# A change to a kernel

A Trainium2 kernel in raw Bass. Each change is traced through the code before it is run; then its result is given, and at the end why.

## The inputs

From the reference program:

~~~python
kernel_name = 'mk_gnn_preln_d1_gnn_r8_5aa3b3'
~~~

The reference program's inputs, by name, type and shape:

~~~text
x: float32 [6250, 128]
src: int32 [100000]
dst: int32 [100000]
edge_attr_128: float32 [100000, 128]
L0_gnn_ni_w: float32 [128, 128]
L0_gnn_ni_b: float32 [128]
L0_gnn_nj_w: float32 [128, 128]
L0_gnn_nj_b: float32 [128]
L0_gnn_e_w: float32 [128, 128]
L0_gnn_e_b: float32 [128]
L0_gnn_attn_proj: float32 [8, 16]
L0_gnn_msg_w: float32 [128, 256]
L0_gnn_msg_b: float32 [128]
L0_gnn_out_w: float32 [128, 128]
L0_gnn_out_b: float32 [128]
~~~

## The kernel

This version passes the check below. Parts that the changes do not touch are left out, as marked.

~~~python
from contextlib import ExitStack
import concourse.bass as bass
from concourse import mybir
from concourse.alu_op_type import AluOpType as ALU
F32 = mybir.dt.float32
BF16 = mybir.dt.bfloat16
I32 = mybir.dt.int32
ACT = mybir.ActivationFunctionType
AX = mybir.AxisListType
ds = bass.ds
P = 128
J = 4
GROUP = P * J
K = 2
Q = J // K
U = 2
R = 4
# ... lines 18 to 24 left out
        self.N, self.E, self.D, self.H = n_nodes, n_edges, dim, heads
        self.HD = dim // heads
        self.NT = -(-n_nodes // (P * U)) * U
# ... lines 28 to 30 left out
        self.EG = -(-full // R) * R
        self.WHOLE = n_edges // GROUP
        self.REST = n_edges - self.WHOLE * GROUP
        self.EC = self.EG * J
# ... lines 35 to 39 left out
        self.ROW = 2 * self.HALF
# ... lines 41 to 51 left out
class Chain:
    def __init__(self, engine, sem):
        self.engine, self.sem, self.n = engine, sem, 0
    def then(self, instruction):
        self.n += 1
        instruction.then_inc(self.sem, 1)
        self.engine.wait_ge(self.sem, self.n)
def gnn_kernel(nc, x, src, dst, edge_attr, w_node, w_edge, w_out, ni_b, nj_b, e_b, msg_b, out_b,
               attn, out):
    N, D = x.shape
    E = src.shape[0]
    H = 8
    pl = Plan(N, E, D, H)
    with ExitStack() as whole:
        def sb(name, shape, dt=F32):
            return whole.enter_context(nc.sbuf_tensor(name, shape, dt))
        t = Tensors(nc)
        t.x, t.src, t.dst, t.edge_attr, t.out = x, src, dst, edge_attr, out
        t.w_node_d, t.w_edge_d, t.w_out_d, t.attn_d, t.out_b_d = w_node, w_edge, w_out, attn, out_b
        t.ni_b, t.nj_b, t.e_b, t.msg_b = ni_b, nj_b, e_b, msg_b
        t.bm = nc.dram_tensor("dst_table", [pl.NT * P, 2 * D], F32).ap()
        t.rows = nc.dram_tensor("sorted_rows", [E + K * P, pl.ROW], F32).ap()
# ... lines 74 to 76 left out
        t.psum = whole.enter_context(nc.psum_tensor("psum", [P, 8, 512], F32))
# ... lines 78 to 81 left out
        t.hot = t.shared[:, 0:pl.EC * pl.NT // 2].bitcast(BF16).rearrange(
            "p (c b) -> p c b", b=pl.NT)
        t.logits = t.shared[:, 0:pl.ST * H]
        t.tile_max = t.shared[:, pl.ST * H:2 * pl.ST * H].rearrange("p (h t) -> p h t", h=H)
        t.node_max = t.shared[:, 2 * pl.ST * H:3 * pl.ST * H].rearrange("p (h t) -> p h t", h=H)
        t.below = t.shared[:, pl.ST * H:2 * pl.ST * H]
        t.masked = t.shared[:, 2 * pl.ST * H:3 * pl.ST * H]
# ... lines 89 to 99 stand in the diff
        t.unit_row = sb("unit_row", [1, pl.SU], I32)
        t.rel = sb("rel", [P, pl.ST])
        t.top = sb("top", [P, H])
        t.wide = sb("wide", [1, 1], I32)
        t.w_edge = sb("w_edge", [P, 2 * D])
# ... lines 105 to 123 left out
def repeat(engine, n, body):
    body(0)
    with engine.Fori(1, n) as i:
        body(i)
# ... lines 128 to 134 stand in the diff
                if u >= lag:
                    step(i, u - lag)
                elif not opening:
                    step(i - 1, u - lag + R)
    body(0, True)
    body(1, False)
    with engine.Fori(2, n) as i:
        body(i, False)
    for u in range(R):
        for lag, step in steps:
            if u < lag:
                step(n - 1, u - lag + R)
def held(engine, register, i, k):
    if isinstance(i, int):
        return i + k
    engine.reg_add(register, i, k)
    return engine.snap(register)
def over(ap, n):
    return ap.unsqueeze(2).to_broadcast([ap.shape[0], ap.shape[1], n])
def under(ap, n):
    return ap.unsqueeze(1).to_broadcast([ap.shape[0], n, ap.shape[1]])
def tables(nc, pl, t):
    D, NT = pl.D, pl.NT
    META = pl.EG // 2
    with ExitStack() as ctx:
        def sb(name, shape, dt=F32):
            return ctx.enter_context(nc.sbuf_tensor(name, shape, dt))
        def sem(name):
            return t.semaphore(name)
# ... lines 164 to 174 left out
        bm_out = sb("bm_out", [P, U, 2 * D])
        meta_i = sb("meta_i", [META, 2, 2, GROUP], I32)
        meta_f = sb("meta_f", [META, 2, 2, GROUP])
        src_f = sb("src_f", [P, pl.EC])
# ... lines 179 to 185 stand in the diff
        meta_loaded = sem("meta_loaded")
        weights_loaded = sem("weights_loaded")
        bias_loaded = sem("bias_loaded")
        consts_ready = sem("consts_ready")
# ... lines 190 to 201 left out
        turned = [sem(f"turned{u}") for u in range(U)]
# ... lines 203 to 208 left out
        turn_ps = [t.psum[:, u, 0:D] for u in range(U)]
# ... lines 210 to 212 left out
        with nc.Block() as block:
            @block.sync
            def _(sp):
# ... lines 216 to 218 left out
                for k, ids in enumerate((t.src, t.dst)):
                    sp.dma_start(meta_i[0:whole0, k, 0, :], ids[0:whole0 * GROUP].rearrange(
                        "(g c) -> g c", c=GROUP)).then_inc(meta_loaded, 16)
                    sp.dma_start(meta_i[0:whole1, k, 1, :],
                                 ids[whole0 * GROUP:pl.WHOLE * GROUP].rearrange(
                                     "(g c) -> g c", c=GROUP)).then_inc(meta_loaded, 16)
# ... lines 225 to 233 left out
                def body(i):
                    for u in range(U):
                        sp.wait_ge(bm_ready[u], i + 1)
                        sp.dma_start(t.bm[ds((i * U + u) * P, P), :],
                                     bm_out[:, u, :]).then_inc(bm_stored[u], 16)
# ... lines 239 to 243 left out
            def _(pool):
                chain = Chain(pool, pool_chain)
                nc.gpsimd.memset(meta_i[:, 0, :, :], NT * P).then_inc(cleared, 1)
                nc.gpsimd.memset(meta_i[:, 1, :, :], 0).then_inc(cleared, 1)
                nc.gpsimd.memset(xs[:, pl.WHOLE_N:NT, :], 0.0).then_inc(cleared, 1)
                nc.gpsimd.memset(zero_row[:, :], 0.0).then_inc(cleared, 1)
                chain.then(nc.gpsimd.memset(t.ones[:, :], 1.0))
# ... lines 251 to 259 stand in the diff
                                        pattern=[[1, P]], compare_op=ALU.is_gt, fill=0.0, base=0,
                                        channel_multiplier=-1).then_inc(consts_ready, 1)
            @block.scalar
            def _(act):
                act.dma_start(w_node[:, :], t.w_node_d).then_inc(weights_loaded, 16)
                act.dma_start(t.w_edge[:, :], t.w_edge_d).then_inc(weights_loaded, 16)
# ... lines 266 to 276 left out
                def body(i):
                    for u in range(U):
                        act.wait_ge(turned[u], i + 1)
                        wait_used(act, projected[u], i)
                        nc.scalar.activation(h_t[:, u, :], turn_ps[u],
                                             ACT.Relu).then_inc(h_ready[u], 1)
# ... lines 283 to 285 left out
            def _(pe):
                pe.wait_ge(consts_ready, 1)
                pe.wait_ge(meta_cast, 1)
                for k in range(2):
                    for half in range(2):
                        for j in range(J):
                            last = nc.tensor.transpose(meta_ps[2 * k + half][:, j, :],
                                                       meta_f[:, k, half, j:GROUP:J],
                                                       t.ident[0:META, 0:META])
                        last.then_inc(meta_turned, 1)
                pe.wait_ge(weights_loaded, 16 * 5)
                def body(i):
                    for u in range(U):
                        pe.wait_ge(normed_ready[u], i + 1)
                        wait_used(pe, h_ready[u], i)
                        nc.tensor.transpose(turn_ps[u], normed[:, u, :],
                                            t.ident[:, :]).then_inc(turned[u], 1)
                    for u in range(U):
                        pe.wait_ge(h_ready[u], i + 1)
                        wait_used(pe, bm_ready[u], i)
                        nc.tensor.matmul(proj_ps[u], h_t[:, u, :], w_node[:, :],
                                         start=True, stop=True).then_inc(projected[u], 1)
                repeat(pe, NT // U, body)
            @block.vector
            def _(dve):
# ... lines 311 to 318 left out
                def body(i):
                    after = held(dve, reg, i, 1)
# ... lines 321 to 324 left out
                    for u in range(U):
                        dve.wait_ge(x_loaded, 32)
                        dve.wait_ge(stats_ready[u], after)
# ... lines 328 to 334 left out
                for k in range(2):
                    for half in range(2):
                        dve.wait_ge(meta_turned, 2 * k + half + 1)
                        to = (src_f if k == 0 else t.dst_i)[:, 0:pl.EC].rearrange(
                            "p (g j) -> p j g", j=J)[:, :, half * META:(half + 1) * META]
                        last = nc.vector.tensor_copy(to, meta_ps[2 * k + half])
# ... lines 341 to 354 left out
                def body(i):
                    for u in range(U):
                        it = i * U + u
                        wait_used(dve, turned[u], i)
                        nc.vector.tensor_scalar(normed[:, u, :], t.nodes_flat[:, ds(it * pl.WM, D)],
                                                mean_var[:, ds(it * 2, 1)], rstd[:, ds(it, 1)],
                                                ALU.subtract, ALU.mult).then_inc(normed_ready[u], 1)
                    for u in range(U):
# ... lines 363 to 365 left out
                        nc.vector.tensor_tensor(t.node_a[:, ds(it * D, D)], proj_ps[u][:, 0:D],
                                                bias[:, 0:D], ALU.add)
                        nc.vector.tensor_tensor(bm_out[:, u, :], proj_ps[u][:, D:3 * D],
                                                bias[:, D:3 * D], ALU.add).then_inc(bm_ready[u], 1)
                repeat(dve, NT // U, body)
                dve.wait_ge(consts_ready, 1)
                step = pl.EC // 8
# ... lines 373 to 379 stand in the diff
    CH = 8
    with ExitStack() as ctx:
        def sb(name, shape, dt=F32):
            return ctx.enter_context(nc.sbuf_tensor(name, shape, dt))
        def sem(name):
            return t.semaphore(name)
        count = sb("count", [P, NT])
        units_i = sb("units_i", [P, NT], I32)
# ... lines 388 to 394 left out
        first_unit = sb("first_unit", [P, C])
        first_row = sb("first_row", [P, C])
        row = sb("row", [P, C])
        row_i = sb("row_i", [P, C], I32)
# ... lines 399 to 404 stand in the diff
        found = sem("units_found")
        stored = sem("units_stored")
        loaded = sem("units_loaded")
        hist = t.psum[:, 0, 0:CH * NT]
        with nc.Block() as block:
            @block.tensor
            def _(pe):
                rhs = t.hot[:, :, :].rearrange("p c b -> p (c b)")
                n = pl.EC // CH
                nc.tensor.matmul(hist, t.ones_bf[:, :], rhs[:, 0:CH * NT], start=True, stop=False)
                with pe.Fori(1, n - 1) as i:
                    nc.tensor.matmul(hist, t.ones_bf[:, :], rhs[:, ds(i * (CH * NT), CH * NT)],
# ... lines 417 to 422 stand in the diff
                               allow_small_or_imprecise_dtypes=True).then_inc(ids_ready, 1)
            @block.vector
# ... lines 425 to 430 stand in the diff
                chain.then(v.tensor_scalar(units[:, :], count[:, :], float(P * K - 1), None, ALU.add))
                chain.then(v.tensor_copy(units_i[:, :], units[:, :]))
                chain.then(v.tensor_scalar(units_i[:, :], units_i[:, :], (P * K).bit_length() - 1, None, ALU.arith_shift_right))
                chain.then(v.tensor_copy(units[:, :], units_i[:, :]))
                chain.then(v.tensor_tensor_scan(ends[:, :], t.ones[:, 0:NT], count[:, :], 0.0,
                                                ALU.mult, ALU.add))
                chain.then(v.tensor_tensor(t.start[:, :], ends[:, :], count[:, :], ALU.subtract))
                chain.then(v.tensor_tensor_scan(ends[:, :], t.ones[:, 0:NT], units[:, :], 0.0,
                                                ALU.mult, ALU.add))
                chain.then(v.tensor_tensor(unit_start[:, :], ends[:, :], units[:, :], ALU.subtract))
                dve.wait_ge(ids_ready, 1)
# ... lines 442 to 460 left out
                v.tensor_copy(base[:, :], base[:, :]).then_inc(found, 1)
# ... lines 462 to 465 left out
            def _(sp):
                sp.wait_ge(found, 1)
                with nc.allow_non_contiguous_dma("a few hundred numbers"):
                    for to, of in ((t.unit_row_d, row_i), (t.unit_bucket_d, bucket_i),
                                   (t.unit_base_d, base)):
                        sp.dma_start(to.rearrange("(c p) -> p c", p=P), of[:, :]).then_inc(stored, 16)
# ... lines 472 to 478 left out
def edges(nc, pl, t):
    D, NT, H2 = pl.D, pl.NT, pl.HALF
    N_IT = pl.EG // U
    JN = J * NT
    with ExitStack() as ctx:
        def sb(name, shape, dt=F32):
            return ctx.enter_context(nc.sbuf_tensor(name, shape, dt))
        def sem(name):
            return t.semaphore(name)
        def sems(name):
# ... lines 489 to 494 stand in the diff
        place = sb("place", [P, U, J], I32)
        place_f = sb("place_f", [P, U, J])
        rank = sb("rank", [P, U, JN])
        group_hot = sb("group_hot", [P, U, NT])
# ... lines 499 to 532 stand in the diff
                last_row = pool.to_reg(pl.E - 1)
                regs = [pool.alloc_register(n) for n in ("after", "after2")]
                def gather(i, after, u):
                    pool.wait_ge(rows_cleared, 1)
                    pool.wait_ge(dst_ready[u], after)
                    wait_used(pool, rows_ready[u], i)
                    for j in range(J):
                        nc.gpsimd.indirect_dma_start(
                            out=got[:, u, j * 2 * D:(j + 1) * 2 * D], out_offset=None,
                            in_=t.bm[:, :],
                            in_offset=bass.IndirectOffsetOnAxis(ap=dst_now[:, u, j:j + 1], axis=0),
                            bounds_check=last_node, oob_is_err=False).then_inc(gathered[u], 16)
# ... lines 545 to 550 stand in the diff
                            out=t.rows[:, :],
                            out_offset=bass.IndirectOffsetOnAxis(ap=place[:, u, j:j + 1], axis=0),
# ... lines 553 to 612 stand in the diff
                v.tensor_scalar(before[:, 0, :], t.start[:, :], 1.0 / P, None,
                                ALU.mult).then_inc(before_ready[0], 1)
# ... lines 615 to 653 stand in the diff
        sp.dma_start(to[:, u, q * K * width:(q + 1) * K * width].rearrange("p (k f) -> p k f", k=K),
                     t.rows[ds(row, K * P), first:first + width].rearrange("(p k) f -> p k f", k=K)
                     ).then_inc(loaded[u], 16)
def logits(nc, pl, t):
    D, H, HD, H2 = pl.D, pl.H, pl.HD, pl.HALF
    N_IT = pl.SG // R
    with ExitStack() as ctx:
        def sb(name, shape, dt=F32):
            return ctx.enter_context(nc.sbuf_tensor(name, shape, dt))
        def sems(name):
            return [t.semaphore(f"{name}{u}") for u in range(R)]
        half = sb("half", [P, R, J * H2])
# ... lines 666 to 668 left out
        loaded, rel_ready, one_ready, one_turned, one_t_ready = map(
            sems, ("half_loaded", "rel_ready", "one_ready", "one_turned", "one_t_ready"))
        summed, copied, leaky, scaled, logit_ready = map(
            sems, ("hidden_summed", "hidden_copied", "leaky_ready", "hidden_scaled", "logit_ready"))
        turn_ps = [t.psum[:, u, :] for u in range(R)]
        hid_ps = [t.psum[:, R + u, :] for u in range(R)]
        with nc.Block() as block:
# ... lines 676 to 682 left out
            def _(pe):
                def turn(i, u):
                    pe.wait_ge(one_ready[u], i + 1)
                    wait_used(pe, one_t_ready[u], i)
                    for j in range(J):
                        last = nc.tensor.transpose(turn_ps[u][:, j * P:(j + 1) * P],
                                                   one[:, u, j * P:(j + 1) * P], t.ident[:, :])
                    last.then_inc(one_turned[u], 1)
                def hidden(i, u):
                    pe.wait_ge(one_t_ready[u], i + 1)
                    wait_used(pe, copied[u], i)
                    for j in range(J):
                        if j % K == 0:
                            b = pe.value_load(t.unit_bucket[0:1, ds((i * R + u) * Q + j // K, 1)],
                                              min_val=0, max_val=pl.NT - 1)
                        to = hid_ps[u][:, j * D:(j + 1) * D]
                        nc.tensor.matmul(to, one_t[:, u, j * P:(j + 1) * P],
                                         t.node_a[:, ds(b * D, D)], start=True, stop=False)
                        last = nc.tensor.matmul(to, t.ident[:, :], half[:, u, j * H2:j * H2 + D],
                                                start=False, stop=True)
                    last.then_inc(summed[u], 1)
                staggered(pe, N_IT, [(0, turn), (1, hidden)])
            @block.scalar
            def _(act):
                def copy_one(i, u):
                    act.wait_ge(one_turned[u], i + 1)
                    wait_used(act, summed[u], i)
                    nc.scalar.copy(one_t[:, u, :], turn_ps[u]).then_inc(one_t_ready[u], 1)
# ... lines 711 to 716 left out
            def _(pool):
                def scale(i, u):
                    pool.wait_ge(leaky[u], i + 1)
                    for j in range(J):
                        h = hid[:, u, j * D:(j + 1) * D]
                        last = nc.gpsimd.tensor_tensor(h, h, t.attn[:, :], ALU.mult)
# ... lines 723 to 725 left out
            def _(dve):
                v = nc.vector
                def one_hot(i, u):
                    col = (i * R + u) * J
                    dve.wait_ge(loaded[u], i * (16 * Q) + 16 * Q)
                    v.tensor_tensor(t.rel[:, ds(col, J)], half[:, u, D:J * H2:H2],
                                    t.tile_base[:, ds(col, J)], ALU.subtract).then_inc(rel_ready[u], 1)
                    dve.wait_ge(rel_ready[u], i + 1)
                    wait_used(dve, one_turned[u], i)
                    v.tensor_tensor(one[:, u, :].rearrange("p (j n) -> p j n", j=J),
                                    over(t.rel[:, ds(col, J)], P), under(t.lane[:, :], J),
                                    ALU.is_equal).then_inc(one_ready[u], 1)
# ... lines 738 to 747 left out
def spread_of_logits(nc, pl, t):
    H, ST = pl.H, pl.ST
    with ExitStack() as ctx:
        def sb(name, shape, dt=F32):
            return ctx.enter_context(nc.sbuf_tensor(name, shape, dt))
        def sem(name):
            return t.semaphore(name)
# ... lines 755 to 762 left out
        ends_ready, ends_turned, diag_ready, top_ready, wide_ready = map(
            sem, ("ends_ready", "ends_turned", "diag_ready", "top_ready", "wide_ready"))
        ends_ps = t.psum[0:H, 0, 0:2 * P].rearrange("h (k p) -> h k p", k=2)
# ... lines 766 to 769 left out
        with nc.Block() as block:
            @block.tensor
            def _(pe):
                pe.wait_ge(ends_ready, 1)
                for k in range(2):
                    last = nc.tensor.transpose(ends_ps[:, k, :], ends[:, k, :], t.ident[:, :])
# ... lines 776 to 804 left out
def maxima(nc, pl, t):
    H, ST = pl.H, pl.ST
    with ExitStack() as ctx:
        def sb(name, shape, dt=F32):
            return ctx.enter_context(nc.sbuf_tensor(name, shape, dt))
        def sem(name):
            return t.semaphore(name)
        def sems(name):
# ... lines 813 to 825 left out
        turn_ps = [t.psum[:, 2 * u:2 * u + 2, :] for u in range(U)]
# ... lines 827 to 829 left out
        N_IT = ST // U
        with nc.Block() as block:
            @block.tensor
            def _(pe):
                wide = pe.value_load(t.wide[0:1, 0:1], min_val=0, max_val=1)
                with pe.If(wide):
                    def turn(i):
                        for u in range(U):
                            pe.wait_ge(spread_ready[u], i + 1)
                            wait_used(pe, tile_done[u], i)
                            for h in range(H):
                                last = nc.tensor.transpose(
# ... lines 842 to 859 left out
            def _(act):
                wide = act.value_load(t.wide[0:1, 0:1], min_val=0, max_val=1)
                with act.If(wide):
                    def copy(i):
                        for u in range(U):
                            act.wait_ge(one_turned[u], i + 1)
                            wait_used(act, max_ready[u], i)
                            nc.scalar.copy(one_t[:, u, :], one_ps[u]).then_inc(one_t_ready[u], 1)
# ... lines 868 to 934 left out
def sums(nc, pl, t):
    D, H, HD, H2, WM = pl.D, pl.H, pl.HD, pl.HALF, pl.WM
    N_IT = pl.SG // R
    with ExitStack() as ctx:
        def sb(name, shape, dt=F32):
            return ctx.enter_context(nc.sbuf_tensor(name, shape, dt))
        def sem(name):
            return t.semaphore(name)
# ... lines 943 to 996 left out
                def one_hot(i, u):
                    wait_used(dve, tile_summed[u], i)
                    v.tensor_tensor(one[:, u, :].rearrange("p (j n) -> p j n", j=J),
                                    over(t.rel[:, ds((i * R + u) * J, J)], P),
                                    under(t.lane[:, :], J), ALU.is_equal).then_inc(one_ready[u], 1)
# ... lines 1002 to 1012 left out
def output(nc, pl, t):
    D, H, HD, WM, NT = pl.D, pl.H, pl.HD, pl.WM, pl.NT
    N_IT = NT // U
    with ExitStack() as ctx:
        def sb(name, shape, dt=F32):
            return ctx.enter_context(nc.sbuf_tensor(name, shape, dt))
        def sem(name):
            return t.semaphore(name)
# ... lines 1021 to 1032 left out
        turn_ps = [t.psum[:, u, 0:D] for u in range(U)]
# ... lines 1034 to 1052 left out
                def body(i):
                    for u in range(U):
                        pe.wait_ge(mean_ready[u], i + 1)
                        wait_used(pe, mean_t_ready[u], i)
                        nc.tensor.transpose(turn_ps[u], mean[:, u, :], t.ident[:, :]).then_inc(mean_turned[u], 1)
                    for u in range(U):
                        pe.wait_ge(mean_t_ready[u], i + 1)
                        wait_used(pe, out_ready[u], i)
                        nc.tensor.matmul(proj_ps[u], mean_t[:, u, :], t.w_out[:, :],
                                         start=True, stop=True).then_inc(projected[u], 1)
# ... lines 1063 to 1065 left out
                def body(i):
                    for u in range(U):
                        act.wait_ge(mean_turned[u], i + 1)
                        wait_used(act, projected[u], i)
                        nc.scalar.copy(mean_t[:, u, :], turn_ps[u]).then_inc(mean_t_ready[u], 1)
# ... lines 1071 to 1081 left out
                def body(i):
                    for u in range(U):
                        b = i * U + u
                        wait_used(dve, mean_turned[u], i)
                        v.tensor_tensor(mean[:, u, :].rearrange("p (h d) -> p h d", d=HD),
                                        t.nodes_flat[:, ds(b * WM, D)].rearrange("p (h d) -> p h d", d=HD),
                                        over(inv_flat[:, ds(b * H, H)], HD),
                                        ALU.mult).then_inc(mean_ready[u], 1)
                    for u in range(U):
                        b = i * U + u
                        dve.wait_ge(projected[u], i + 1)
                        v.tensor_tensor(xs[:, ds(b * D, D)], xs[:, ds(b * D, D)], proj_ps[u],
                                        ALU.add).then_inc(out_ready[u], 1)
# ... lines 1095 to 1101 left out
    D = arr("x").shape[1]
# ... lines 1103 to 1120 left out
~~~

## The check

Each version is built for the chip and then run in the instruction-level simulator with its race detector on. The run must end, and the outputs must be finite and agree with the reference within bounds. A version can fail by a data race, a semaphore race, a deadlock, NaN or inf, wrong values, a read of memory that it has not written, or a refusal by the build. The simulator fills memory that was never written with NaN and refuses most reads of bytes that still belong to an earlier tile.

## Change 1, to the kernel above

~~~diff
--- before.py
+++ after.py
@@ -89,11 +89,16 @@
         t.ident = sb("ident", [P, P])
         t.ones = sb("ones", [P, P])
         t.ones_bf = sb("ones_bf", [P, P], BF16)
+        t.ident_bf = sb("ident_bf", [P, P], BF16)
+        t.lane_bf = sb("lane_bf", [P, P], BF16)
         t.before_bf = sb("before_bf", [P, P], BF16)
         t.lane = sb("lane", [P, P])
         t.id1 = sb("id1", [P, pl.EC])
         t.pad_off = sb("pad_off", [P, pl.EC])
         t.dst_i = sb("dst_i", [P, pl.EC + U * J], I32)
+        t.dst_rel = sb("dst_rel", [P, pl.EC], BF16)
+        t.window_base = sb("window_base", [1, pl.EG], I32)
+        t.near = sb("near", [1, 1], I32)
         t.start = sb("start", [P, pl.NT])
         t.tile_base = sb("tile_base", [P, pl.ST])
         t.unit_bucket = sb("unit_bucket", [1, pl.SU], I32)
@@ -128,7 +133,7 @@
 def wait_used(engine, semaphore, value):
     if not (isinstance(value, int) and value == 0):
         engine.wait_ge(semaphore, value)
-def staggered(engine, n, steps):
+def staggered(engine, n, steps, R=R):
     def body(i, opening):
         for u in range(R):
             for lag, step in steps:
@@ -179,7 +184,6 @@
         src_i = sb("src_i", [P, pl.EC], I32)
         hi_i = sb("hi_i", [P, pl.EC], I32)
         hi_bf = sb("hi_bf", [P, pl.EC], BF16)
-        lane_bf = sb("lane_bf", [P, P], BF16)
         zero_row = sb("zero_row", [P, K * pl.ROW])
         cleared = sem("cleared")
         x_loaded = sem("x_loaded")
@@ -251,9 +255,12 @@
                 nc.gpsimd.memset(t.ones_bf[:, :], 1.0)
                 nc.gpsimd.iota(t.lane[:, :], [[1, P]], base=0, channel_multiplier=0,
                                allow_small_or_imprecise_dtypes=True)
-                nc.gpsimd.iota(lane_bf[:, :], [[1, P]], base=0, channel_multiplier=0,
+                nc.gpsimd.iota(t.lane_bf[:, :], [[1, P]], base=0, channel_multiplier=0,
                                allow_small_or_imprecise_dtypes=True)
                 nc.gpsimd.affine_select(out=t.ident[:, :], in_=t.ones[:, :], pattern=[[1, P]],
+                                        compare_op=ALU.is_equal, fill=0.0, base=0,
+                                        channel_multiplier=-1)
+                nc.gpsimd.affine_select(out=t.ident_bf[:, :], in_=t.ones[:, :], pattern=[[1, P]],
                                         compare_op=ALU.is_equal, fill=0.0, base=0,
                                         channel_multiplier=-1)
                 nc.gpsimd.affine_select(out=t.before_bf[:, :], in_=t.ones[:, :],
@@ -373,7 +380,7 @@
                 for c in range(0, pl.EC, step):
                     nc.vector.tensor_tensor(t.hot[:, c:c + step, :],
                                             over(hi_bf[:, c:c + step], NT),
-                                            under(lane_bf[:, 0:NT], step), ALU.is_equal)
+                                            under(t.lane_bf[:, 0:NT], step), ALU.is_equal)
 def buckets(nc, pl, t):
     NT, SU = pl.NT, pl.SU
     C = -(-pl.SU // P)
@@ -399,6 +406,22 @@
         bucket_i = sb("bucket_i", [P, C], I32)
         base = sb("base", [P, C])
         unit_base = sb("unit_base", [P, SU])
+        EG, META = pl.EG, pl.EG // 2
+        dst_f = sb("dst_f", [P, pl.EC])
+        ends_of = sb("ends_of", [P, 2, EG])
+        padded = sb("padded", [P, 2, pl.EC])
+        per_group = sb("per_group", [META, 2, 2])
+        group_row = sb("group_row", [1, 2, EG])
+        most = sb("most", [1, 1])
+        ends_ready = sem("dst_ends_ready")
+        ends_turned = sem("dst_ends_turned")
+        group_ready = sem("dst_group_ready")
+        group_turned = sem("dst_group_turned")
+        row_ready = sem("dst_row_ready")
+        base_spread = sem("dst_base_spread")
+        ends_ps = t.psum[0:META, 1, :]
+        row_ps = t.psum[0:1, 2, 0:2 * EG]
+        base_ps = t.psum[:, 3, 0:EG]
         counted = sem("counted")
         ids_ready = sem("ids_ready")
         order = sem("bucket_order")
@@ -417,6 +440,23 @@
                                      start=False, stop=False)
                 nc.tensor.matmul(hist, t.ones_bf[:, :], rhs[:, (n - 1) * CH * NT:n * CH * NT],
                                  start=False, stop=True).then_inc(counted, 1)
+                pe.wait_ge(ends_ready, 1)
+                for k in range(2):
+                    for half in range(2):
+                        last = nc.tensor.transpose(
+                            ends_ps[:, (2 * k + half) * P:(2 * k + half + 1) * P],
+                            ends_of[:, k, half * META:(half + 1) * META], t.ident[:, :])
+                last.then_inc(ends_turned, 1)
+                pe.wait_ge(group_ready, 1)
+                for k in range(2):
+                    for half in range(2):
+                        last = nc.tensor.transpose(
+                            row_ps[:, (2 * k + half) * META:(2 * k + half + 1) * META],
+                            per_group[:, k, half:half + 1], t.ident[0:META, 0:META])
+                last.then_inc(group_turned, 1)
+                pe.wait_ge(row_ready, 1)
+                nc.tensor.matmul(base_ps, t.ones[0:1, :], group_row[:, 0, :],
+                                 start=True, stop=True).then_inc(base_spread, 1)
             @block.gpsimd
             def _(pool):
                 nc.gpsimd.iota(unit_id[:, :], [[P, C]], base=0, channel_multiplier=1,
@@ -425,6 +465,35 @@
             def _(dve):
                 chain = Chain(dve, order)
                 v = nc.vector
+                chain.then(v.tensor_copy(dst_f[:, :], t.dst_i[:, 0:pl.EC]))
+                v.tensor_tensor(padded[:, 0, :], dst_f[:, :], t.pad_off[:, :], ALU.add)
+                chain.then(v.tensor_tensor(padded[:, 1, :], dst_f[:, :], t.pad_off[:, :],
+                                           ALU.subtract))
+                v.tensor_reduce(ends_of[:, 0, :], padded[:, 0, :].rearrange(
+                    "p (g j) -> p g j", j=J), AX.X, ALU.min)
+                chain.then(v.tensor_reduce(ends_of[:, 1, :], padded[:, 1, :].rearrange(
+                    "p (g j) -> p g j", j=J), AX.X, ALU.max))
+                v.tensor_copy(most[:, :], ends_of[0:1, 0, 0:1]).then_inc(ends_ready, 1)
+                dve.wait_ge(ends_turned, 1)
+                v.tensor_reduce(per_group[:, 0, :], ends_ps[:, 0:2 * P].rearrange(
+                    "g (h e) -> g h e", e=P), AX.X, ALU.min)
+                chain.then(v.tensor_reduce(per_group[:, 1, :], ends_ps[:, 2 * P:4 * P].rearrange(
+                    "g (h e) -> g h e", e=P), AX.X, ALU.max))
+                chain.then(v.tensor_scalar(per_group[:, 0, :], per_group[:, 0, :],
+                                           float((NT - 1) * P), None, ALU.min))
+                v.tensor_tensor(per_group[:, 1, :], per_group[:, 1, :], per_group[:, 0, :],
+                                ALU.subtract).then_inc(group_ready, 1)
+                dve.wait_ge(group_turned, 1)
+                v.tensor_copy(t.window_base[:, :], row_ps[:, 0:EG])
+                v.tensor_copy(group_row[:, :, :].rearrange("a k g -> a (k g)"),
+                              row_ps).then_inc(row_ready, 1)
+                dve.wait_ge(row_ready, 1)
+                chain.then(v.tensor_reduce(most[:, :], group_row[:, 1, :], AX.X, ALU.max))
+                v.tensor_scalar(t.near[:, :], most[:, :], float(P) - 0.5, None, ALU.is_lt)
+                dve.wait_ge(base_spread, 1)
+                v.tensor_tensor(t.dst_rel[:, :].rearrange("p (g j) -> p g j", j=J),
+                                dst_f[:, :].rearrange("p (g j) -> p g j", j=J),
+                                over(base_ps, J), ALU.subtract)
                 dve.wait_ge(counted, 1)
                 chain.then(v.tensor_reduce(count[:, :], hist.rearrange("p (c b) -> p b c", c=CH),
                                            AX.X, ALU.add))
@@ -489,6 +558,9 @@
             return [sem(f"{name}{u}") for u in range(U)]
         feat = sb("feat", [P, U, J * D])
         feat_t = sb("feat_t", [P, U, J * P])
+        window = sb("window", [P, U, 2 * D])
+        dst_hot = sb("dst_hot", [P, U, J * P], BF16)
+        dst_hot_t = sb("dst_hot_t", [P, U, J * P])
         got = sb("got", [P, U, J * 2 * D])
         rows = sb("rows", [P, U, J * pl.ROW])
         dst_now = sb("dst_now", [P, U, J], I32)
@@ -499,34 +571,60 @@
         before = sb("before", [P, U, NT])
         feat_loaded, turned, turned_copied, multiplied = map(
             sems, ("feat_loaded", "feat_turned", "feat_t_ready", "product_ready"))
-        gathered, dst_ready, ranked, picked, place_sum, place_num, place_ready = map(
-            sems, ("gathered", "dst_ready", "ranked", "picked", "place_sum", "place_num", "place_ready"))
+        window_loaded, dst_hot_ready, dst_hot_turned, dst_hot_copied = map(
+            sems, ("window_loaded", "dst_hot_ready", "dst_hot_turned", "dst_hot_t_ready"))
+        gathered, dst_ready, ranked, picked, place_sum, place_ready, ids_ready = map(
+            sems, ("gathered", "dst_ready", "ranked", "picked", "place_sum", "place_ready",
+                   "ids_ready"))
         hot_summed, before_ready, rows_ready, scattered = map(
             sems, ("hot_summed", "before_ready", "rows_ready", "scattered"))
         rows_cleared = sem("rows_cleared")
         turn_ps = [t.psum[:, u, :] for u in range(U)]
         prod_ps = [t.psum[:, 2 + 2 * u:4 + 2 * u, :] for u in range(U)]
         rank_ps = [t.psum[:, 6 + u, 0:JN] for u in range(U)]
+        hot_ps = [t.psum[:, 6 + u, 256:256 + J * P // 2].bitcast(BF16) for u in range(U)]
+        assert JN <= 256
         hot = t.hot.rearrange("p c b -> p (c b)")
         feat_d = t.edge_attr[0:pl.WHOLE * GROUP, :].rearrange("(g p j) f -> g p (j f)", p=P, j=J)
         rest_p = pl.REST // J
+        def rows_view(u):
+            return rows[:, u, :].rearrange("p (k f) -> p k f", f=H2)[:, :, 0:D]
+        def prod_view(u):
+            return prod_ps[u].rearrange("p b (k f) -> p (b k) f", f=D)
+        def by_kind(engine, program):
+            near = engine.value_load(t.near[0:1, 0:1], min_val=0, max_val=1)
+            with engine.If(near):
+                program(True)
+            with engine.Else():
+                program(False)
         with nc.Block() as block:
             @block.sync
             def _(sp):
-                def body(i):
-                    for u in range(U):
-                        wait_used(sp, turned[u], i)
-                        sp.dma_start(feat[:, u, :], feat_d[ds(i * U + u, 1), :, :].rearrange(
-                            "a p f -> (a p) f")).then_inc(feat_loaded[u], 16)
-                repeat(sp, N_IT - 1, body)
-                for u in range(U):
-                    g = (N_IT - 1) * U + u
-                    sp.wait_ge(turned[u], N_IT - 1)
-                    if g < pl.WHOLE:
-                        sp.dma_start(feat[:, u, :], feat_d[g, :, :]).then_inc(feat_loaded[u], 16)
-                    else:
-                        sp.dma_start(feat[0:rest_p, u, :], t.edge_attr[g * GROUP:pl.E, :].rearrange(
-                            "(p j) f -> p (j f)", j=J)).then_inc(feat_loaded[u], 16)
+                def load_window(i, u):
+                    wait_used(sp, multiplied[u], i)
+                    base = sp.value_load(t.window_base[0:1, ds(i * U + u, 1)], min_val=0,
+                                         max_val=(NT - 1) * P)
+                    sp.dma_start(window[:, u, :], t.bm[ds(base, P), :]).then_inc(window_loaded[u], 16)
+                def program(near):
+                    def body(i):
+                        for u in range(U):
+                            wait_used(sp, turned[u], i)
+                            sp.dma_start(feat[:, u, :], feat_d[ds(i * U + u, 1), :, :].rearrange(
+                                "a p f -> (a p) f")).then_inc(feat_loaded[u], 16)
+                            if near:
+                                load_window(i, u)
+                    repeat(sp, N_IT - 1, body)
+                    for u in range(U):
+                        g = (N_IT - 1) * U + u
+                        sp.wait_ge(turned[u], N_IT - 1)
+                        if g < pl.WHOLE:
+                            sp.dma_start(feat[:, u, :], feat_d[g, :, :]).then_inc(feat_loaded[u], 16)
+                        else:
+                            sp.dma_start(feat[0:rest_p, u, :], t.edge_attr[g * GROUP:pl.E, :].rearrange(
+                                "(p j) f -> p (j f)", j=J)).then_inc(feat_loaded[u], 16)
+                        if near:
+                            load_window(N_IT - 1, u)
+                by_kind(sp, program)
             @block.gpsimd
             def _(pool):
                 last_node = pool.to_reg(NT * P - 1)
@@ -545,6 +643,7 @@
                 def scatter(after, u):
                     pool.wait_ge(rows_cleared, 1)
                     pool.wait_ge(place_ready[u], after)
+                    pool.wait_ge(ids_ready[u], after)
                     pool.wait_ge(rows_ready[u], after)
                     for j in range(J):
                         nc.gpsimd.indirect_dma_start(
@@ -553,60 +652,97 @@
                             in_=rows[:, u, j * pl.ROW:(j + 1) * pl.ROW], in_offset=None,
                             bounds_check=last_row, oob_is_err=False).then_inc(scattered[u], 16)
                 nc.gpsimd.memset(rows[:, :, :], 0.0).then_inc(rows_cleared, 1)
-                gather(0, 1, 0)
-                def body(i):
-                    after, after2 = held(pool, regs[0], i, 1), held(pool, regs[1], i, 2)
-                    gather(i, after, 1)
-                    scatter(after, 0)
-                    gather(after, after2, 0)
-                    scatter(after, 1)
-                repeat(pool, N_IT - 1, body)
-                gather(N_IT - 1, N_IT, 1)
-                scatter(N_IT, 0)
-                scatter(N_IT, 1)
+                def program(near):
+                    if near:
+                        def body(i):
+                            after = held(pool, regs[0], i, 1)
+                            scatter(after, 0)
+                            scatter(after, 1)
+                        repeat(pool, N_IT, body)
+                        return
+                    gather(0, 1, 0)
+                    def body(i):
+                        after, after2 = held(pool, regs[0], i, 1), held(pool, regs[1], i, 2)
+                        gather(i, after, 1)
+                        scatter(after, 0)
+                        gather(after, after2, 0)
+                        scatter(after, 1)
+                    repeat(pool, N_IT - 1, body)
+                    gather(N_IT - 1, N_IT, 1)
+                    scatter(N_IT, 0)
+                    scatter(N_IT, 1)
+                by_kind(pool, program)
                 for u in range(U):
                     pool.wait_ge(scattered[u], 16 * J * N_IT)
             @block.scalar
             def _(act):
-                def body(i):
-                    for u in range(U):
-                        act.wait_ge(turned[u], i + 1)
-                        wait_used(act, multiplied[u], i)
-                        nc.scalar.copy(feat_t[:, u, :], turn_ps[u]).then_inc(turned_copied[u], 1)
-                repeat(act, N_IT, body)
+                def turned_feat(i, u):
+                    act.wait_ge(turned[u], i + 1)
+                    wait_used(act, multiplied[u], i)
+                    nc.scalar.copy(feat_t[:, u, :], turn_ps[u]).then_inc(turned_copied[u], 1)
+                def turned_hot(i, u):
+                    act.wait_ge(dst_hot_turned[u], i + 1)
+                    wait_used(act, multiplied[u], i)
+                    nc.scalar.copy(dst_hot_t[:, u, :], hot_ps[u]).then_inc(dst_hot_copied[u], 1)
+                def to_rows(i, u):
+                    act.wait_ge(multiplied[u], i + 1)
+                    wait_used(act, scattered[u], i * (16 * J))
+                    nc.scalar.copy(rows_view(u), prod_view(u)).then_inc(rows_ready[u], 1)
+                def program(near):
+                    if near:
+                        staggered(act, N_IT, [(0, turned_feat), (0, turned_hot), (1, to_rows)], U)
+                    else:
+                        staggered(act, N_IT, [(0, turned_feat)], U)
+                act.wait_ge(rows_cleared, 1)
+                by_kind(act, program)
             @block.tensor
             def _(pe):
-                def body(i):
-                    for u in range(U):
-                        pe.wait_ge(feat_loaded[u], i * 16 + 16)
-                        wait_used(pe, turned_copied[u], i)
-                        for j in range(J):
-                            last = nc.tensor.transpose(turn_ps[u][:, j * P:(j + 1) * P],
-                                                       feat[:, u, j * D:(j + 1) * D], t.ident[:, :])
-                        last.then_inc(turned[u], 1)
-                    for u in range(U):
-                        c0 = (i * U + u) * JN
-                        pe.wait_ge(before_ready[u], i + 1)
-                        wait_used(pe, picked[u], i)
-                        nc.tensor.matmul(rank_ps[u], t.before_bf[:, :], hot[:, ds(c0, JN)],
-                                         start=True, stop=False)
-                        for j in range(J - 1):
-                            for k in range(j + 1, J):
-                                nc.tensor.matmul(rank_ps[u][:, k * NT:(k + 1) * NT], t.ones_bf[:, :],
-                                                 hot[:, ds(c0 + j * NT, NT)], start=False, stop=False)
-                        for j in range(J):
-                            last = nc.tensor.matmul(rank_ps[u][:, j * NT:(j + 1) * NT], t.ones[:, :],
-                                                    before[:, u, :], start=False, stop=j == J - 1)
-                        last.then_inc(ranked[u], 1)
-                    for u in range(U):
-                        pe.wait_ge(turned_copied[u], i + 1)
-                        wait_used(pe, rows_ready[u], i)
-                        for j in range(J):
-                            last = nc.tensor.matmul(
-                                prod_ps[u][:, j // 2, (j % 2) * 2 * D:(j % 2 + 1) * 2 * D],
-                                feat_t[:, u, j * P:(j + 1) * P], t.w_edge[:, :], start=True, stop=True)
-                        last.then_inc(multiplied[u], 1)
-                repeat(pe, N_IT, body)
+                def turn_feat(i, u):
+                    pe.wait_ge(feat_loaded[u], i * 16 + 16)
+                    wait_used(pe, turned_copied[u], i)
+                    for j in range(J):
+                        last = nc.tensor.transpose(turn_ps[u][:, j * P:(j + 1) * P],
+                                                   feat[:, u, j * D:(j + 1) * D], t.ident[:, :])
+                    last.then_inc(turned[u], 1)
+                def turn_hot(i, u):
+                    pe.wait_ge(dst_hot_ready[u], i + 1)
+                    wait_used(pe, dst_hot_copied[u], i)
+                    for j in range(J):
+                        last = nc.tensor.transpose(hot_ps[u][:, j * P:(j + 1) * P],
+                                                   dst_hot[:, u, j * P:(j + 1) * P], t.ident_bf[:, :])
+                    last.then_inc(dst_hot_turned[u], 1)
+                def rank_edges(i, u):
+                    c0 = (i * U + u) * JN
+                    pe.wait_ge(before_ready[u], i + 1)
+                    wait_used(pe, picked[u], i)
+                    nc.tensor.matmul(rank_ps[u], t.before_bf[:, :], hot[:, ds(c0, JN)],
+                                     start=True, stop=False)
+                    for j in range(J - 1):
+                        for k in range(j + 1, J):
+                            nc.tensor.matmul(rank_ps[u][:, k * NT:(k + 1) * NT], t.ones_bf[:, :],
+                                             hot[:, ds(c0 + j * NT, NT)], start=False, stop=False)
+                    nc.tensor.matmul(rank_ps[u].rearrange("p (j b) -> p j b", j=J), t.ones[:, :],
+                                     under(before[:, u, :], J), start=False,
+                                     stop=True).then_inc(ranked[u], 1)
+                def product(i, u, near):
+                    pe.wait_ge(turned_copied[u], i + 1)
+                    if near:
+                        pe.wait_ge(dst_hot_copied[u], i + 1)
+                        pe.wait_ge(window_loaded[u], i * 16 + 16)
+                    wait_used(pe, rows_ready[u], i)
+                    for j in range(J):
+                        to = prod_ps[u][:, j // 2, (j % 2) * 2 * D:(j % 2 + 1) * 2 * D]
+                        last = nc.tensor.matmul(to, feat_t[:, u, j * P:(j + 1) * P],
+                                                t.w_edge[:, :], start=True, stop=not near)
+                        if near:
+                            last = nc.tensor.matmul(to, dst_hot_t[:, u, j * P:(j + 1) * P],
+                                                    window[:, u, :], start=False, stop=True)
+                    last.then_inc(multiplied[u], 1)
+                def program(near):
+                    steps = [(0, turn_feat)] + [(0, turn_hot)] * near
+                    steps += [(0, rank_edges), (1, lambda i, u: product(i, u, near))]
+                    staggered(pe, N_IT, steps, U)
+                by_kind(pe, program)
             @block.vector
             def _(dve):
                 v = nc.vector
@@ -615,39 +751,49 @@
                 for u in range(U):
                     v.tensor_copy(dst_now[:, u, :], t.dst_i[:, u * J:(u + 1) * J]).then_inc(dst_ready[u], 1)
                 dve.wait_ge(rows_cleared, 1)
-                def body(i):
-                    for u in range(U):
-                        nxt, more = (u + 1) % U, (u + 1) // U
-                        col = (i * U + u) * J
-                        wait_used(dve, ranked[nxt], i + more)
-                        v.tensor_reduce(group_hot[:, u, :], hot[:, ds(col * NT, JN)].rearrange(
-                            "p (j b) -> p b j", j=J), AX.X, ALU.add).then_inc(hot_summed[u], 1)
-                        dve.wait_ge(hot_summed[u], i + 1)
-                        dve.wait_ge(before_ready[u], i + 1)
-                        v.tensor_tensor(before[:, nxt, :], before[:, u, :], group_hot[:, u, :],
-                                        ALU.add).then_inc(before_ready[nxt], 1)
-                    for u in range(U):
-                        col = (i * U + u) * J
-                        dve.wait_ge(ranked[u], i + 1)
-                        v.tensor_tensor(rank[:, u, :], rank_ps[u], hot[:, ds(col * NT, JN)],
-                                        ALU.mult).then_inc(picked[u], 1)
-                        dve.wait_ge(picked[u], i + 1)
-                        v.tensor_reduce(place_f[:, u, :], rank[:, u, :].rearrange(
-                            "p (j b) -> p j b", j=J), AX.X, ALU.add).then_inc(place_sum[u], 1)
-                        dve.wait_ge(place_sum[u], i + 1)
-                        wait_used(dve, scattered[u], i * (16 * J))
-                        v.tensor_tensor(place[:, u, :], place_f[:, u, :], t.pad_off[:, ds(col, J)],
-                                        ALU.add).then_inc(place_ready[u], 1)
-                        v.tensor_copy(rows[:, u, D:J * pl.ROW:pl.ROW], t.id1[:, ds(col, J)])
-                        dve.wait_ge(multiplied[u], i + 1)
-                        dve.wait_ge(gathered[u], i * (16 * J) + 16 * J)
-                        v.tensor_tensor(
-                            rows[:, u, :].rearrange("p (k f) -> p k f", f=H2)[:, :, 0:D],
-                            prod_ps[u].rearrange("p b (k f) -> p (b k) f", f=D),
-                            got[:, u, :].rearrange("p (k f) -> p k f", f=D),
-                            ALU.add).then_inc(rows_ready[u], 1)
-                        v.tensor_copy(dst_now[:, u, :], t.dst_i[:, ds(col + U * J, J)]).then_inc(dst_ready[u], 1)
-                repeat(dve, N_IT, body)
+                def one_hot(i, u):
+                    wait_used(dve, dst_hot_turned[u], i)
+                    v.tensor_tensor(dst_hot[:, u, :].rearrange("p (j n) -> p j n", j=J),
+                                    over(t.dst_rel[:, ds((i * U + u) * J, J)], P),
+                                    under(t.lane_bf[:, :], J), ALU.is_equal).then_inc(dst_hot_ready[u], 1)
+                def count_on(i, u):
+                    nxt, more = (u + 1) % U, (u + 1) // U
+                    col = (i * U + u) * J
+                    wait_used(dve, ranked[nxt], i + more)
+                    v.tensor_reduce(group_hot[:, u, :], hot[:, ds(col * NT, JN)].rearrange(
+                        "p (j b) -> p b j", j=J), AX.X, ALU.add).then_inc(hot_summed[u], 1)
+                    dve.wait_ge(hot_summed[u], i + 1)
+                    dve.wait_ge(before_ready[u], i + 1)
+                    v.tensor_tensor(before[:, nxt, :], before[:, u, :], group_hot[:, u, :],
+                                    ALU.add).then_inc(before_ready[nxt], 1)
+                def find_place(i, u):
+                    col = (i * U + u) * J
+                    dve.wait_ge(ranked[u], i + 1)
+                    v.tensor_tensor(rank[:, u, :], rank_ps[u], hot[:, ds(col * NT, JN)],
+                                    ALU.mult).then_inc(picked[u], 1)
+                    dve.wait_ge(picked[u], i + 1)
+                    v.tensor_reduce(place_f[:, u, :], rank[:, u, :].rearrange(
+                        "p (j b) -> p j b", j=J), AX.X, ALU.add).then_inc(place_sum[u], 1)
+                    dve.wait_ge(place_sum[u], i + 1)
+                    wait_used(dve, scattered[u], i * (16 * J))
+                    v.tensor_tensor(place[:, u, :], place_f[:, u, :], t.pad_off[:, ds(col, J)],
+                                    ALU.add).then_inc(place_ready[u], 1)
+                    v.tensor_copy(rows[:, u, D:J * pl.ROW:pl.ROW],
+                                  t.id1[:, ds(col, J)]).then_inc(ids_ready[u], 1)
+                def add_gathered(i, u):
+                    dve.wait_ge(multiplied[u], i + 1)
+                    dve.wait_ge(gathered[u], i * (16 * J) + 16 * J)
+                    v.tensor_tensor(rows_view(u), prod_view(u),
+                                    got[:, u, :].rearrange("p (k f) -> p k f", f=D),
+                                    ALU.add).then_inc(rows_ready[u], 1)
+                    v.tensor_copy(dst_now[:, u, :], t.dst_i[:, ds((i * U + u) * J + U * J, J)]
+                                  ).then_inc(dst_ready[u], 1)
+                def program(near):
+                    if near:
+                        staggered(dve, N_IT, [(0, one_hot), (0, count_on), (1, find_place)], U)
+                    else:
+                        staggered(dve, N_IT, [(0, count_on), (1, find_place), (1, add_gathered)], U)
+                by_kind(dve, program)
 def load_units(nc, pl, t, sp, i, u, to, first, width, loaded):
     for q in range(Q):
         row = sp.value_load(t.unit_row[0:1, ds((i * R + u) * Q + q, 1)], min_val=0, max_val=pl.E)
~~~

### Trace

1. Hunks in order.
- Whole-kernel tensors: ident_bf, lane_bf, dst_rel [P, EC] BF16, window_base [1, EG] I32, near [1, 1] I32.
- `staggered` takes R as a parameter.
- tables: lane_bf moves to t, and ident_bf is built by affine_select.
- buckets: six semaphores, scratch tensors, and PSUM banks 1, 2 and 3. PE gains transposes and a K=1 matmul. DVE gains the reductions that write window_base, near and dst_rel.
- edges: window, dst_hot, dst_hot_t; semaphores window_loaded, dst_hot_*, ids_ready; hot_ps in columns 256:512 of bank 6+u, beside rank_ps.
- All five engines branch on near. PE, ACT and DVE become staggered. In the near branch ACT writes rows. The J rank matmuls become one broadcast matmul.

2. Are the new constants written before they are read? `t.lane_bf` and `t.ident_bf` are Pool writes placed before the affine_select that ends in `.then_inc(consts_ready, 1)`. DVE waits for that before building hot. ident_bf is first read in edges, two blocks later.

3. buckets shapes. ends_of[:, k, half*META:...] is [128, META], transposed into [META, 128] at column (2k+half)*128 of bank 1, so 512 columns fill one bank. per_group[:, k, half:half+1] is [META, 1] and becomes [1, META] in bank 2. The order k, half, g matches group_row [1, 2, EG]. base_ps is ones[0:1, :] transposed times group_row[:, 0, :], giving [128, EG] in bank 3. hist stays in bank 0, so DVE reads and PE writes use different banks.

4. buckets order. dst_f is chained, and the chained second padded write covers the first on the in-order Vector queue. The ends_of writes are chained before the copy that increments ends_ready. PE waits for ends_ready, DVE for ends_turned, PE for group_ready, DVE for group_turned, PE for row_ready, DVE for base_spread. Each increment precedes the next wait, so no cycle forms. `most` is reduced only after `dve.wait_ge(row_ready, 1)`, and near follows through the chain. dst_rel has only one PSUM input, base_ps.

5. Values. Padding edges have dst 0. Adding pad_off removes them from the min, and subtracting it removes them from the max, provided it is large; its fill is left out, but place already depends on it. near means max-min <= 127. dst_rel then lies in 0..127 for real edges, exact in bf16. A pad's value is -base, which matches no lane, or lane 0 when base is 0; that row is dropped by its out-of-range place. The clamp to (NT-1)*P keeps `t.bm[ds(base, P), :]` inside NT*P rows.

6. staggered with R=2. Trip 0: lag0(0,0), lag0(0,1), lag1(0,0). Trip 1: lag0(1,0), lag1(0,1), lag0(1,1), lag1(1,0). The tail runs lag1(n-1,1). Every pair runs once.

7. Can the near branch lock up? count_on(1,0) waits for ranked[1]>=1, and rank_edges(0,1) needs before_ready[1]>=1 from count_on(0,0). rank_edges(1,1) needs picked[1]>=1 from find_place(0,1), which DVE issues right after count_on(1,0). load_window(1,1) waits for multiplied[1]>=1. product(0,1) comes after turn_feat(1,0), whose feat DMA was already issued by SP. find_place(1,0) waits for scattered[0]>=64; scatter(1,0) needs place_ready, ids_ready and rows_ready at 1, all from trip 0. A middle trip shifts these by i, and the last SP loads keep the same waits. No cycle appears.

8. The far branch. gather(i+1, 0) needs dst_ready[0]>=i+2 from add_gathered(i,0), and that needs gathered[0]>=64(i+1), issued one step earlier by Pool. It closes, and hot_ps is not touched there.

9. Rows in the near branch. ACT writes columns 0:D of each half-row after scattered[u]>=64i. DVE writes column D after the same count. The bytes are disjoint, and scatter waits for both rows_ready and ids_ready. window is reloaded only after multiplied[u]>=i, with one DMA per semaphore in flight.

10. Operands. hot_ps is 256 fp32 columns viewed as 512 bf16. A bf16 transpose into PSUM with unit step and even runs that start on a 4-byte boundary is legal, and ScalarE may read bf16 from PSUM. The product adds fp32 to fp32 in one start/stop pair per slice. The broadcast rank matmul writes J*NT <= 256 columns.

11. Does sharing bank 6+u hold up? For u=0, trip 0, PE issues turn_hot(0,0) into bank 6 columns 256:512 and increments dst_hot_turned[0] to 1. ACT may then run `nc.scalar.copy(dst_hot_t[:, u, :], hot_ps[u])`, a read of bank 6 on all partitions. PE's next step is rank_edges(0,0). Its only waits are `pe.wait_ge(before_ready[u], i + 1)`, already met by the initial value, and `wait_used(pe, picked[u], i)`, skipped at 0. Its first matmul writes bank 6 columns 0:JN. Nothing makes it wait for dst_hot_copied[0]>=1; the first such wait is in product(0,0), later on PE. So a PE write and an ACT read of one bank and the same quadrants are unordered.

12. The other direction. turn_hot(1,0) waits for dst_hot_ready[0]>=2 and dst_hot_copied[0]>=1, not picked[0]. DVE issues one_hot(1,0) after find_place(0,0), so this PE write is mostly held behind the rank_ps read by Vector order. However, ACT's read of hot_ps(0,0) and DVE's read of rank_ps(0,0) in find_place have no order between them either. The Trainium skill's PSUM page says that two engines on one bank and quadrant collide even at disjoint columns, reads against reads included, and that the hardware does not arbitrate. `assert JN <= 256` only separates the bytes.

13. Is the branch taken? It depends on drawn dst values that are not printed. If the groups span more than 128 nodes, the conflict never executes. The added window path suggests destinations that lie close together.

14. SBUF growth is about a dozen KiB, and the total cannot be formed from the printed lines.

15. Weighing: deadlock, values and bounds close at the lines quoted. The standing fault is the unordered access to bank 6+u between rank_edges on PE and the hot_ps copy on ACT, reached in the first near trip. The doubt is whether near is 1 and whether disjoint columns of a bank are flagged. The forecast is a PSUM bank conflict.

Verdict before the run: it fails with a data race (chance of passing: 42 in 100).

### Result

The version failed with a data race.

~~~text
PsumBankConflict: PSUM bank conflict (core 0): Activation READ(psum) and the earlier PE WRITE(psum) both use PSUM bank 6, partitions 0-31, and nothing orders them: the earlier instruction is PE instruction #239 and engine Activation is only synchronized with PE instructions through #231.
Prior Instruction I-1037 :  PE Matmult out=[dt.float32@psum_set+3072:[[4096, 128], [1, 200]]] in=[dt.float32@before_set:[[100, 128], [0, 4], [1, 50]], dt.float32@ones_set:[[128, 128], [1, 128]]] start_tensor_calc=False stop_tensor_calc=True tile_size=(128, 128) tile_position=(0, 0)  update:S[ranked0]++1
Current Instruction I-919 : ACT TensorCopy wait:S[dst_hot_turned0]>=1 out=[dt.float32@dst_hot_t_set:[[1024, 128], [1, 512]]] in=[dt.bfloat16@psum_set+6656:[[8192, 128], [1, 512]]]  update:S[dst_hot_t_ready0]++1
~~~

## Trying a fix

Step 11 found it: PE #239 is I-1037, the last matmul of `rank_edges(0, 0)`; I-919 is ACT's `hot_ps[0]` copy, synchronized with PE only through #231. A near-only PE wait for `dst_hot_copied[u]`, after the transposes, must separate them, for bank 7 too.

~~~diff
--- before.py
+++ after.py
@@ -712,4 +712,5 @@
                                                    dst_hot[:, u, j * P:(j + 1) * P], t.ident_bf[:, :])
                     last.then_inc(dst_hot_turned[u], 1)
+                    pe.wait_ge(dst_hot_copied[u], i + 1)
                 def rank_edges(i, u):
                     c0 = (i * U + u) * JN
~~~

The rank matmuls now follow ACT's copy. Before the next `turn_hot`, DVE has waited for `picked[u]`, so the other direction closes through `dst_hot_ready[u]`. ACT's copy needs only `multiplied[u]` at `i`, from a product that PE issued earlier, so no cycle forms. The far branch never calls `turn_hot`. No space is added. The risk left is a later fault in the window, row or left-out lines. Chance of passing: 83 in 100.

The patched version passed the check.

The pass confirms that the one wait in `turn_hot` removes the conflict in the near branch; the patched version was not run on a chip. It is a cure: no rank matmul can start before ACT's copy ends. It gives up that overlap. The wait could stand at the head of `rank_edges` instead, for near only; PE would meet it at the same point of its order. "Needs only `multiplied[u]`" is false: `turned_hot` also has `act.wait_ge(dst_hot_turned[u], i + 1)`. The transposes that raise that count stand before the new wait in PE's queue, and the run that passed met no deadlock.

## Why change 1 failed

The Trainium skill's PSUM page gives the rule: two engines on one bank and quadrant collide even at disjoint columns. On a chip an actual overlap raises PSUM_COLLISION and can give wrong data; whether this pair overlaps in time there is not run. Before the change `rank_ps` had its bank to itself in this block, and `ranked` and `picked` ordered its PE writes and DVE reads.

The trace in hindsight. The forecast was right, and step 11 decided it. The result settles step 13's doubt, since the ACT copy of `hot_ps` exists only in the near branch, and step 15's doubt about disjoint columns. Step 5 rested on the left-out fill of `pad_off`, and step 14 formed no total. Step 12's "mostly" is weaker than the code: `find_place` waits for `picked[u]` before DVE goes on to the next `one_hot`, so that direction is fully ordered. Step 12's further pair, ACT's read of `hot_ps` against DVE's read of `rank_ps`, was not reported. In the patched version PE's new wait and `ranked` order it.

To carry over. When a change places a second PSUM tensor in a bank already in use, check that every pair of accesses by different engines to that bank and quadrant is ordered, directly or through a chain of waits, even where their columns are disjoint or both only read.
